# A change to a kernel

A Trainium2 kernel in raw Bass. Each change is traced through the code before it is run; then its result is given, and at the end why.

## The kernel

This version passes the check below.

~~~python
from contextlib import ExitStack
import concourse.bass as bass
from concourse import mybir
F32 = mybir.dt.float32
BF16 = mybir.dt.bfloat16
I32 = mybir.dt.int32
U32 = mybir.dt.uint32
ALU = mybir.AluOpType
ACT = mybir.ActivationFunctionType
AX = mybir.AxisListType.X
P = 128
def flamingo_block(
    nc: bass.Bass,
    x: bass.AP,
    ctx_in: bass.AP,
    attn_params: bass.AP,
    row_params: bass.AP,
    shared_w: bass.AP,
    routed_w: bass.AP,
    out: bass.AP,
):
    B, S, D = x.shape
    E = routed_w.shape[0]
    H = shared_w.shape[1] // 3
    HJ = H // P
    HALF = B // 2
    SCALE = float(D) ** -0.5
    EPS = 1e-5
    BIG = 3.0e38
    TOP = 2
    TILES = TOP * B * S // P + E - 1
    ROUTE_CONSTS = 6
    ROUND = 1.5 * 2.0 ** (23 + P.bit_length() - 1)
    GROUP = 4
    GROUPS = -(-TILES // GROUP)
    UP_RING = 4
    assert S == P and D == P and HALF * P == 512
    with ExitStack() as stack:
        def sb(name, shape, dt=F32):
            return stack.enter_context(nc.sbuf_tensor(name, shape, dt))
        def sem(name):
            return stack.enter_context(nc.semaphore(name))
        bank = [stack.enter_context(nc.psum_tensor(f"bank{i}", [P, 512], F32)) for i in range(8)]
        x_sb = sb("x_sb", [P, B, D])
        ctx_sb = sb("ctx_sb", [P, B, D])
        params = sb("params", [P, 4 * D + 2 + E])
        wo_sb, wq_sb, wk_sb, wv_sb = (params[:, m * D:(m + 1) * D] for m in range(4))
        bq_col, bv_col = params[:, 4 * D:4 * D + 1], params[:, 4 * D + 1:4 * D + 2]
        rw_sb = params[:, 4 * D + 2:4 * D + 2 + E]
        rows = sb("rows", [P, D + E + 2])
        bo_row, ebias, gains = rows[0:1, 0:D], rows[:, D:D + E], rows[:, D + E:D + E + 2]
        shared_sb = sb("shared_sb", [P, 3 * H])
        w1s, w2s = shared_sb[:, 0:H], shared_sb[:, H:2 * H]
        w3s = shared_sb[:, 2 * H:3 * H].rearrange("p (j d) -> p j d", j=HJ)
        ident = sb("ident", [P, P])
        ones_row = sb("ones_row", [1, P])
        ones_mat = sb("ones_mat", [P, P])
        bv_mat = sb("bv_mat", [P, P])
        neg_half = sb("neg_half", [P, HALF])
        expert_index = sb("expert_index", [P, E])
        half_less = sb("half_less", [1, E], BF16)
        zeros = sb("zeros", [P, D])
        ones_bf = sb("ones_bf", [P, P], BF16)
        earlier_token = sb("earlier_token", [P, P], BF16)
        expert_order = sb("expert_order", [E, 2, E])
        tile_start = sb("tile_start", [1, TILES])
        woT = sb("woT", [P, D])
        qk_w = sb("qk_w", [P, D])
        vo_w = sb("vo_w", [P, D])
        u_col = sb("u_col", [P, 1])
        tanh_g = sb("tanh_g", [P, 2])
        out_bias = sb("out_bias", [P, D])
        stats = sb("stats", [P, 2, B, 6])
        mean_var = sb("mean_var", [P, 2, B, 2])
        var_eps = sb("var_eps", [P, 2, B])
        rstd = sb("rstd", [P, 2, B])
        xn = sb("xn", [P, B, D])
        xb = sb("xb", [P, B, D])
        ctxT = sb("ctxT", [P, B, S])
        xnT = sb("xnT", [P, B, S])
        gT = sb("gT", [P, B, S])
        vo = sb("vo", [P, B, D])
        row_max = sb("row_max", [P, B])
        neg_max = sb("neg_max", [P, B])
        probs = sb("probs", [P, B, S])
        row_sum = sb("row_sum", [P, B])
        inv_sum = sb("inv_sum", [P, B])
        coef = sb("coef", [P, B])
        probsT = sb("probsT", [P, B, S])
        x2 = sb("x2", [P, B, D])
        x2n = sb("x2n", [P, B, D])
        x2nT = sb("x2nT", [P, B, S])
        scores = sb("scores", [P, B, E])
        sel = sb("sel", [P, B, E])
        top_values = sb("top_values", [P, B, 8])
        top_index = sb("top_index", [P, B, 8], U32)
        onehot = sb("onehot", [P, 2, B, E])
        chosen = sb("chosen", [P, B, E], BF16)
        padded_count = sb("padded_count", [E, P])
        picked_rank = sb("picked_rank", [P, TOP * B, E])
        slot = sb("slot", [P, TOP * B], U32)
        passed = sb("passed", [1, TILES, E])
        tile_expert_f = sb("tile_expert_f", [1, TILES])
        tile_expert = sb("tile_expert", [1, TILES], I32)
        picked_score = sb("picked_score", [P, TOP, B, E])
        gate_raw = sb("gate_raw", [P, TOP * B])
        gates = sb("gates", [P, TOP * B])
        silu_t = sb("silu_t", [P, 2, 512])
        hid = sb("hid", [P, HJ, 512])
        acc = sb("acc", [P, B, D])
        tile_w = sb("tile_w", [P, TILES, 3 * P])
        tile_x = sb("tile_x", [P, TILES, D])
        tile_xT = sb("tile_xT", [P, GROUPS, GROUP * P])
        tile_silu = sb("tile_silu", [P, 2, P])
        tile_hid = sb("tile_hid", [P, 3, P])
        tile_y = sb("tile_y", [P, TILES, D])
        picked_y = sb("picked_y", [P, TOP * B, D])
        part = sb("part", [P, B, D])
        final = sb("final", [P, B, D])
        sorted_x = nc.dram_tensor("sorted_x", [TILES * P, D], F32).ap()
        sorted_y = nc.dram_tensor("sorted_y", [TILES * P, D], F32).ap()
        params_loaded = sem("params_loaded")
        rows_loaded = sem("rows_loaded")
        ctx_loaded = [sem(f"ctx_loaded{i}") for i in range(2)]
        x_loaded = [sem(f"x_loaded{i}") for i in range(2)]
        shared_loaded = sem("shared_loaded")
        rows_zeroed = sem("rows_zeroed")
        rows_scattered = sem("rows_scattered")
        tile_x_loaded = [sem(f"tile_x_loaded{g}") for g in range(GROUPS)]
        tile_w_loaded = [sem(f"tile_w_loaded{j}") for j in range(TILES)]
        y_stored = sem("y_stored")
        y_gathered = [sem(f"y_gathered{b}") for b in range(B)]
        chosen_ready = sem("chosen_ready")
        counts_done = sem("counts_done")
        padded_ready = sem("padded_ready")
        ranks_done = sem("ranks_done")
        slot_ready = sem("slot_ready")
        tile_expert_ready = sem("tile_expert_ready")
        tile_turned = sem("tile_turned")
        tile_xT_ready = sem("tile_xT_ready")
        part_ready = sem("part_ready")
        final_ready = sem("final_ready")
        zeroed = sem("zeroed")
        consts_ready = sem("consts_ready")
        ident_ready = sem("ident_ready")
        zeros_ready = sem("zeros_ready")
        route_consts_ready = sem("route_consts_ready")
        bv_ready = sem("bv_ready")
        tanh_ready = sem("tanh_ready")
        wo_turned = sem("wo_turned")
        woT_ready = sem("woT_ready")
        fused_done = sem("fused_done")
        fused_ready = sem("fused_ready")
        bias_ready = sem("bias_ready")
        ctx_turned = sem("ctx_turned")
        ctxT_ready = sem("ctxT_ready")
        stats_ready = sem("stats_ready")
        moments_ready = sem("moments_ready")
        var_ready = sem("var_ready")
        rstd_ready = sem("rstd_ready")
        xn_ready = sem("xn_ready")
        xn_turned = sem("xn_turned")
        xnT_ready = sem("xnT_ready")
        xb_ready = sem("xb_ready")
        vo_done = sem("vo_done")
        vo_ready = sem("vo_ready")
        g_done = sem("g_done")
        g_ready = sem("g_ready")
        scores_done = sem("scores_done")
        max_ready = sem("max_ready")
        neg_ready = sem("neg_ready")
        probs_ready = sem("probs_ready")
        inv_ready = sem("inv_ready")
        coef_ready = sem("coef_ready")
        probs_turned = sem("probs_turned")
        probsT_ready = sem("probsT_ready")
        pv_done = sem("pv_done")
        x2_ready = sem("x2_ready")
        x2n_ready = sem("x2n_ready")
        x2n_turned = sem("x2n_turned")
        x2nT_ready = sem("x2nT_ready")
        logits_done = sem("logits_done")
        sigmoid_ready = sem("sigmoid_ready")
        route_step = sem("route_step")
        gates_ready = sem("gates_ready")
        up_done = sem("up_done")
        silu_ready = sem("silu_ready")
        hid_ready = sem("hid_ready")
        down_done = sem("down_done")
        acc_ready = sem("acc_ready")
        r_up_done = sem("r_up_done")
        r_silu_ready = sem("r_silu_ready")
        r_hid_ready = sem("r_hid_ready")
        r_down_done = sem("r_down_done")
        tile_y_ready = sem("tile_y_ready")
        stored = sem("stored")
        block = stack.enter_context(nc.Block())
        x_dram = x.rearrange("b s d -> s b d")
        c_dram = ctx_in.rearrange("b s d -> s b d")
        o_dram = out.rearrange("b s d -> s b d")
        def halves(h):
            return slice(h * HALF, (h + 1) * HALF)
        @block.sync
        def _(sp):
            for h in range(2):
                sp.dma_start(x_sb[:, halves(h), :], x_dram[:, halves(h), :]).then_inc(x_loaded[h], 16)
            sp.dma_start(ctx_sb[:, halves(1), :], c_dram[:, halves(1), :]).then_inc(ctx_loaded[1], 16)
            sp.dma_start(shared_sb[:, :], shared_w).then_inc(shared_loaded, 16)
            sp.wait_ge(zeros_ready, 1)
            sp.dma_start(sorted_x.rearrange("(j p) d -> p j d", p=P), zeros[:, None, :].to_broadcast([P, TILES, D]))\
              .then_inc(rows_zeroed, 16)
            sp.wait_ge(tile_expert_ready, 1)
            for j in range(TILES):
                e = sp.value_load(tile_expert[0:1, j:j + 1], min_val=0, max_val=E - 1)
                sp.dma_start(tile_w[:, j, :], routed_w[bass.ds(e, 1), :, :].rearrange("e p f -> (e p) f"))\
                  .then_inc(tile_w_loaded[j], 16)
            for g in range(GROUPS):
                lo, hi = GROUP * g, min(GROUP * (g + 1), TILES)
                sp.wait_ge(tile_y_ready, g + 1)
                sp.dma_start(sorted_y.rearrange("(j p) d -> p j d", p=P)[:, lo:hi, :], tile_y[:, lo:hi, :])\
                  .then_inc(y_stored, 16)
            for q in range(B // 2):
                sp.wait_ge(final_ready, 2 * q + 2)
                sp.dma_start(o_dram[:, 2 * q:2 * q + 2, :], final[:, 2 * q:2 * q + 2, :]).then_inc(stored, 16)
            sp.wait_ge(stored, 16 * (B // 2))
        @block.gpsimd
        def _(pool):
            pool.memset(ident[:, :], 0.0).then_inc(zeroed, 1)
            pool.wait_ge(zeroed, 1)
            pool.affine_select(out=ident[:, :], in_=ident[:, :], compare_op=ALU.not_equal, fill=1.0,
                               base=0, pattern=[[-1, P]], channel_multiplier=1).then_inc(ident_ready, 1)
            pool.memset(neg_half[:, :], -0.5).then_inc(consts_ready, 1)
            pool.memset(ones_mat[:, :], 1.0).then_inc(consts_ready, 1)
            pool.memset(ones_row[:, :], 1.0).then_inc(consts_ready, 1)
            pool.memset(zeros[:, :], 0.0).then_inc(zeros_ready, 1)
            def inverse_deviation(n, h):
                pool.wait_ge(var_ready, 2 * n + h + 1)
                pool.tensor_tensor(rstd[:, n, halves(h)], var_eps[:, n, halves(h)], neg_half[:, :], ALU.pow)\
                    .then_inc(rstd_ready, 1)
            pool.wait_ge(consts_ready, 3)
            inverse_deviation(0, 0)
            inverse_deviation(0, 1)
            pool.memset(ones_bf[:, :], 1.0).then_inc(route_consts_ready, 1)
            pool.memset(half_less[:, :], 0.5 * (P - 1)).then_inc(route_consts_ready, 1)
            pool.iota(expert_index[:, :], pattern=[[1, E]], base=0, channel_multiplier=0,
                      allow_small_or_imprecise_dtypes=True).then_inc(route_consts_ready, 1)
            pool.iota(tile_start[:, :], pattern=[[P, TILES]], base=0, channel_multiplier=0,
                      allow_small_or_imprecise_dtypes=True).then_inc(route_consts_ready, 1)
            pool.memset(earlier_token[:, :], 1.0).then_inc(zeroed, 1)
            pool.memset(expert_order[:, :, :], 1.0).then_inc(zeroed, 1)
            pool.wait_ge(zeroed, 3)
            pool.affine_select(out=earlier_token[:, :], in_=earlier_token[:, :], compare_op=ALU.is_gt, fill=0.0,
                               base=0, pattern=[[1, P]], channel_multiplier=-1).then_inc(route_consts_ready, 1)
            pool.affine_select(out=expert_order[:, :, :], in_=expert_order[:, :, :], compare_op=ALU.is_gt, fill=0.0,
                               base=0, pattern=[[1, 2], [1, E]], channel_multiplier=-1).then_inc(route_consts_ready, 1)
            pool.wait_ge(bias_ready, 1)
            for h in range(2):
                pool.wait_ge(x_loaded[h], 16)
                pool.tensor_tensor(xb[:, halves(h), :], x_sb[:, halves(h), :],
                                   out_bias[:, None, :].to_broadcast([P, HALF, D]), ALU.add).then_inc(xb_ready, 1)
            inverse_deviation(1, 0)
            inverse_deviation(1, 1)
            pool.wait_ge(rows_zeroed, 16)
            pool.wait_ge(slot_ready, 1)
            for b in range(B):
                pool.wait_ge(x2n_ready, b + 1)
                for k in range(TOP):
                    pool.indirect_dma_start(sorted_x[:, :], bass.IndirectOffsetOnAxis(slot[:, k * B + b:k * B + b + 1], 0),
                                            x2n[:, b, :], None).then_inc(rows_scattered, 16)
            pool.wait_ge(y_stored, 16 * GROUPS)
            for b in range(B):
                for k in range(TOP):
                    pool.indirect_dma_start(picked_y[:, k * B + b, :], None, sorted_y[:, :],
                                            bass.IndirectOffsetOnAxis(slot[:, k * B + b:k * B + b + 1], 0))\
                        .then_inc(y_gathered[b], 16)
        @block.scalar
        def _(act):
            act.dma_start(params[:, :], attn_params).then_inc(params_loaded, 16)
            act.dma_start(ctx_sb[:, halves(0), :], c_dram[:, halves(0), :]).then_inc(ctx_loaded[0], 16)
            act.dma_start(rows[:, :], row_params.to_broadcast([P, D + E + 2])).then_inc(rows_loaded, 16)
            nc.scalar.preload_act_table(ACT.Exp)
            act.wait_ge(rows_loaded, 16)
            nc.scalar.activation(tanh_g[:, :], gains, ACT.Tanh).then_inc(tanh_ready, 1)
            act.wait_ge(wo_turned, 1)
            nc.scalar.copy(woT[:, :], bank[0][:, 0:128]).then_inc(woT_ready, 1)
            act.wait_ge(fused_done, 1)
            nc.scalar.copy(qk_w[:, :], bank[1][:, 0:128]).then_inc(fused_ready, 1)
            nc.scalar.copy(u_col[:, :], bank[1][:, 128:129]).then_inc(fused_ready, 1)
            act.wait_ge(fused_done, 2)
            nc.scalar.copy(vo_w[:, :], bank[0][:, 128:256]).then_inc(fused_ready, 1)
            act.wait_ge(tanh_ready, 1)
            nc.scalar.mul(out_bias[:, :], bank[0][:, 256:384], tanh_g[:, 0:1]).then_inc(bias_ready, 1)
            for h in range(2):
                act.wait_ge(ctx_turned, h + 1)
                nc.scalar.copy(ctxT[:, halves(h), :], bank[2 + h][:, :].rearrange("p (b s) -> p b s", b=HALF)).then_inc(ctxT_ready, 1)
            for h in range(2):
                act.wait_ge(xn_turned, h + 1)
                nc.scalar.copy(xnT[:, halves(h), :], bank[4 + h][:, :].rearrange("p (b s) -> p b s", b=HALF)).then_inc(xnT_ready, 1)
            for h in range(2):
                act.wait_ge(neg_ready, h + 1)
                for b in range(HALF):
                    k = HALF * h + b
                    nc.scalar.activation(probs[:, k, :], bank[2 + h][:, b * S:(b + 1) * S], ACT.Exp,
                                         bias=neg_max[:, k:k + 1], scale=SCALE,
                                         accum_out=row_sum[:, k:k + 1]).then_inc(probs_ready, 1)
            for h in range(2):
                act.wait_ge(vo_done, h + 1)
                nc.scalar.copy(vo[:, halves(h), :], bank[6 + h][:, :].rearrange("p (b s) -> p b s", b=HALF)).then_inc(vo_ready, 1)
            nc.scalar.preload_act_table(ACT.Sigmoid)
            for h in range(2):
                act.wait_ge(x2n_turned, h + 1)
                nc.scalar.copy(x2nT[:, halves(h), :], bank[h][:, :].rearrange("p (b s) -> p b s", b=HALF)).then_inc(x2nT_ready, 1)
            act.wait_ge(logits_done, 1)
            nc.scalar.activation(scores[:, :, :], bank[2][:, 0:B * E].rearrange("p (b e) -> p b e", b=B), ACT.Sigmoid)\
                .then_inc(sigmoid_ready, 1)
            nc.scalar.preload_act_table(ACT.Silu)
            for k in range(2 * HJ):
                act.wait_ge(up_done, k + 1)
                if k >= 2:
                    act.wait_ge(hid_ready, k - 1)
                nc.scalar.activation(silu_t[:, k % 2, :], bank[4 + 2 * (k % 2)][:, :], ACT.Silu).then_inc(silu_ready, 1)
            act.wait_ge(rows_scattered, 16 * TOP * B)
            for g in range(GROUPS):
                lo, hi = GROUP * g, min(GROUP * (g + 1), TILES)
                act.dma_start(tile_x[:, lo:hi, :], sorted_x.rearrange("(j p) d -> p j d", p=P)[:, lo:hi, :])\
                    .then_inc(tile_x_loaded[g], 16)
            def turned(g):
                act.wait_ge(tile_turned, g + 1)
                n = P * (min(GROUP * (g + 1), TILES) - GROUP * g)
                nc.scalar.copy(tile_xT[:, g, 0:n], bank[2 + g % 2][:, 0:n]).then_inc(tile_xT_ready, 1)
            turned(0)
            turned(1)
            for j in range(TILES):
                act.wait_ge(r_up_done, j + 1)
                if j >= 2:
                    act.wait_ge(r_hid_ready, j - 1)
                nc.scalar.activation(tile_silu[:, j % 2, :], bank[4 + j % UP_RING][:, 0:P], ACT.Silu).then_inc(r_silu_ready, 1)
                if j % GROUP == 1 and j // GROUP + 2 < GROUPS:
                    turned(j // GROUP + 2)
        @block.vector
        def _(dve):
            def moments(n, src, h):
                for b in range(HALF):
                    k = HALF * h + b
                    nc.vector.bn_stats(stats[:, n, k, :], src[:, k, :]).then_inc(stats_ready, 1)
                for b in range(HALF):
                    k = HALF * h + b
                    dve.wait_ge(stats_ready, B * n + k + 1)
                    nc.vector.bn_aggr(mean_var[:, n, k, :], stats[:, n, k, :]).then_inc(moments_ready, 1)
                dve.wait_ge(moments_ready, B * n + HALF * (h + 1))
                nc.vector.tensor_scalar(var_eps[:, n, halves(h)], mean_var[:, n, halves(h), 1], EPS, None, ALU.add)\
                    .then_inc(var_ready, 1)
            def normalise(n, src, dst, h, ready):
                dve.wait_ge(rstd_ready, 2 * n + h + 1)
                for b in range(HALF):
                    k = HALF * h + b
                    nc.vector.tensor_scalar(dst[:, k, :], src[:, k, :], mean_var[:, n, k, 0:1], rstd[:, n, k:k + 1],
                                            ALU.subtract, ALU.mult).then_inc(ready, 1)
            for h in range(2):
                dve.wait_ge(x_loaded[h], 16)
                moments(0, x_sb, h)
            dve.wait_ge(params_loaded, 16)
            dve.wait_ge(consts_ready, 3)
            nc.vector.tensor_scalar(bv_mat[:, :], ones_mat[:, :], bv_col, None, ALU.mult).then_inc(bv_ready, 1)
            for h in range(2):
                dve.wait_ge(moments_ready, B)
                normalise(0, x_sb, xn, h, xn_ready)
            for h in range(2):
                dve.wait_ge(g_done, h + 1)
                dve.wait_ge(fused_ready, 3)
                nc.vector.tensor_scalar(gT[:, halves(h), :], bank[h][:, :].rearrange("p (b s) -> p b s", b=HALF),
                                        u_col[:, 0:1], None, ALU.add).then_inc(g_ready, 1)
            for h in range(2):
                dve.wait_ge(scores_done, h + 1)
                nc.vector.reduce_max(row_max[:, halves(h)], bank[2 + h][:, :].rearrange("p (b s) -> p b s", b=HALF), AX)\
                    .then_inc(max_ready, 1)
                dve.wait_ge(max_ready, h + 1)
                nc.vector.tensor_scalar(neg_max[:, halves(h)], row_max[:, halves(h)], -SCALE, None, ALU.mult).then_inc(neg_ready, 1)
            for h in range(2):
                dve.wait_ge(probs_ready, HALF * (h + 1))
                nc.vector.reciprocal(inv_sum[:, halves(h)], row_sum[:, halves(h)]).then_inc(inv_ready, 1)
                dve.wait_ge(tanh_ready, 1)
                dve.wait_ge(inv_ready, h + 1)
                nc.vector.tensor_scalar(coef[:, halves(h)], inv_sum[:, halves(h)], tanh_g[:, 0:1], None, ALU.mult).then_inc(coef_ready, 1)
                dve.wait_ge(probs_turned, h + 1)
                nc.vector.tensor_copy(probsT[:, halves(h), :], bank[4 + h][:, :].rearrange("p (b s) -> p b s", b=HALF)).then_inc(probsT_ready, 1)
            for h in range(2):
                dve.wait_ge(pv_done, h + 1)
                dve.wait_ge(coef_ready, h + 1)
                dve.wait_ge(xb_ready, h + 1)
                for b in range(HALF):
                    k = HALF * h + b
                    nc.vector.scalar_tensor_tensor(x2[:, k, :], bank[6 + h][:, b * D:(b + 1) * D], coef[:, k:k + 1],
                                                   xb[:, k, :], ALU.mult, ALU.add).then_inc(x2_ready, 1)
                dve.wait_ge(x2_ready, HALF * (h + 1))
                moments(1, x2, h)
            dve.wait_ge(moments_ready, 2 * B)
            for h in range(2):
                normalise(1, x2, x2n, h, x2n_ready)
            steps = [0]
            def step(ins):
                ins.then_inc(route_step, 1)
                steps[0] += 1
                dve.wait_ge(route_step, steps[0])
            dve.wait_ge(sigmoid_ready, 1)
            dve.wait_ge(rows_loaded, 16)
            step(nc.vector.tensor_tensor(sel[:, :, :], scores[:, :, :], ebias[:, None, :].to_broadcast([P, B, E]), ALU.add))
            for b in range(B):
                last = nc.vector.max(top_values[:, b, :], sel[:, b, :])
            step(last)
            for b in range(B):
                last = nc.vector.max_index(top_index[:, b, :], top_values[:, b, :], sel[:, b, :])
            step(last)
            dve.wait_ge(route_consts_ready, ROUTE_CONSTS)
            for k in range(TOP):
                last = nc.vector.tensor_tensor(onehot[:, k], expert_index[:, None, :].to_broadcast([P, B, E]),
                                               top_index[:, :, k:k + 1].to_broadcast([P, B, E]), ALU.is_equal)
            step(last)
            nc.vector.tensor_tensor(chosen[:, :, :], onehot[:, 0], onehot[:, 1], ALU.add).then_inc(chosen_ready, 1)
            def slots():
                dve.wait_ge(counts_done, 1)
                nc.vector.tensor_scalar(padded_count[:, :], bank[2][0:E, 128:256], ROUND, -ROUND, ALU.add, ALU.add)\
                    .then_inc(padded_ready, 1)
                dve.wait_ge(ranks_done, 1)
                step(nc.vector.tensor_tensor(picked_rank[:, :, :].rearrange("p (k b) e -> p k (b e)", k=TOP),
                                             onehot[:, :, :, :].rearrange("p k b e -> p k (b e)"),
                                             bank[3][:, None, 0:B * E].to_broadcast([P, TOP, B * E]), ALU.mult))
                with nc.allow_low_precision(reason="whole numbers below 2^24"):
                    nc.vector.reduce_sum(slot[:, :], picked_rank[:, :, :], AX).then_inc(slot_ready, 1)
                step(nc.vector.tensor_tensor(passed[:, :, :], bank[2][0:1, None, 256 + E:256 + 2 * E].to_broadcast([1, TILES, E]),
                                             tile_start[:, :, None].to_broadcast([1, TILES, E]), ALU.is_le))
                step(nc.vector.reduce_sum(tile_expert_f[:, :], passed[:, :, :], AX))
                nc.vector.tensor_scalar(tile_expert[:, :], tile_expert_f[:, :], float(E - 1), None, ALU.min).then_inc(tile_expert_ready, 1)
            def make_gates():
                step(nc.vector.tensor_tensor(picked_score[:, :, :, :].rearrange("p k b e -> p k (b e)"),
                                             onehot[:, :, :, :].rearrange("p k b e -> p k (b e)"),
                                             scores[:, :, :].rearrange("p b e -> p (b e)")[:, None, :].to_broadcast([P, TOP, B * E]), ALU.mult))
                step(nc.vector.reduce_sum(gate_raw[:, :], picked_score[:, :, :, :].rearrange("p k b e -> p (k b) e"), AX))
                nc.vector.tensor_scalar(gates[:, :], gate_raw[:, :], tanh_g[:, 1:2], None, ALU.mult).then_inc(gates_ready, 1)
            slots()
            make_gates()
            for t in range(2):
                for j in range(HJ):
                    k = HJ * t + j
                    dve.wait_ge(silu_ready, k + 1)
                    if t == 1:
                        dve.wait_ge(down_done, 1)
                    nc.vector.tensor_tensor(hid[:, j, :], silu_t[:, k % 2, :], bank[5 + 2 * (k % 2)][:, :], ALU.mult)\
                        .then_inc(hid_ready, 1)
                dve.wait_ge(down_done, t + 1)
                nc.vector.scalar_tensor_tensor(acc[:, halves(t), :], bank[t][:, :].rearrange("p (b s) -> p b s", b=HALF), tanh_g[:, 1:2],
                                               x2[:, halves(t), :], ALU.mult, ALU.add).then_inc(acc_ready, 1)
            def evacuate(g):
                n = P * (min(GROUP * (g + 1), TILES) - GROUP * g)
                dve.wait_ge(r_down_done, min(GROUP * (g + 1), TILES))
                nc.vector.tensor_copy(tile_y[:, GROUP * g:GROUP * g + n // P, :].rearrange("p j d -> p (j d)"),
                                      bank[g % 2][:, 0:n]).then_inc(tile_y_ready, 1)
            for j in range(TILES):
                dve.wait_ge(r_silu_ready, j + 1)
                if j >= 3:
                    dve.wait_ge(r_down_done, j - 2)
                nc.vector.tensor_tensor(tile_hid[:, j % 3, :], tile_silu[:, j % 2, :], bank[4 + j % UP_RING][:, P:2 * P], ALU.mult)\
                    .then_inc(r_hid_ready, 1)
                if j % GROUP == 2 and j > GROUP:
                    evacuate(j // GROUP - 1)
            evacuate(GROUPS - 1)
            dve.wait_ge(gates_ready, 1)
            dve.wait_ge(acc_ready, 2)
            for b in range(B):
                dve.wait_ge(y_gathered[b], 32)
                nc.vector.scalar_tensor_tensor(part[:, b, :], picked_y[:, b, :], gates[:, b:b + 1], acc[:, b, :],
                                               ALU.mult, ALU.add).then_inc(part_ready, 1)
                dve.wait_ge(part_ready, b + 1)
                nc.vector.scalar_tensor_tensor(final[:, b, :], picked_y[:, B + b, :], gates[:, B + b:B + b + 1], part[:, b, :],
                                               ALU.mult, ALU.add).then_inc(final_ready, 1)
        @block.tensor
        def _(pe):
            pe.wait_ge(ident_ready, 1)
            pe.wait_ge(params_loaded, 16)
            nc.tensor.transpose(bank[0][:, 0:128], wo_sb, ident[:, :]).then_inc(wo_turned, 1)
            nc.tensor.matmul(bank[1][:, 0:128], wq_sb, wk_sb, start=True, stop=True)
            nc.tensor.matmul(bank[1][:, 128:129], wk_sb, bq_col, start=True, stop=True).then_inc(fused_done, 1)
            pe.wait_ge(woT_ready, 1)
            nc.tensor.matmul(bank[0][:, 128:256], wv_sb, woT[:, :], start=True, stop=True)
            pe.wait_ge(bv_ready, 1)
            pe.wait_ge(rows_loaded, 16)
            pe.wait_ge(consts_ready, 3)
            nc.tensor.matmul(bank[0][:, 256:384], bv_mat[:, :], woT[:, :], start=True, stop=False)
            nc.tensor.matmul(bank[0][:, 256:384], ones_row[:, :], bo_row, start=False, stop=True).then_inc(fused_done, 1)
            def turn(dst, src, h, done):
                for b in range(HALF):
                    last = nc.tensor.transpose(dst[:, b * P:(b + 1) * P], src[:, HALF * h + b, :], ident[:, :])
                last.then_inc(done, 1)
            for h in range(2):
                pe.wait_ge(ctx_loaded[h], 16)
                turn(bank[2 + h], ctx_sb, h, ctx_turned)
            for h in range(2):
                pe.wait_ge(xn_ready, HALF * (h + 1))
                turn(bank[4 + h], xn, h, xn_turned)
            pe.wait_ge(fused_ready, 3)
            pe.wait_ge(bias_ready, 1)
            for h in range(2):
                pe.wait_ge(xnT_ready, h + 1)
                nc.tensor.matmul(bank[h][:, :], qk_w[:, :], xnT[:, halves(h), :], start=True, stop=True).then_inc(g_done, 1)
            for h in range(2):
                pe.wait_ge(g_ready, h + 1)
                for b in range(HALF):
                    k = HALF * h + b
                    last = nc.tensor.matmul(bank[2 + h][:, b * P:(b + 1) * P], gT[:, k, :], ctxT[:, k, :], start=True, stop=True)
                last.then_inc(scores_done, 1)
            for h in range(2):
                pe.wait_ge(ctxT_ready, h + 1)
                for b in range(HALF):
                    last = nc.tensor.matmul(bank[6 + h][:, b * P:(b + 1) * P], ctxT[:, HALF * h + b, :], vo_w[:, :], start=True, stop=True)
                last.then_inc(vo_done, 1)
            for h in range(2):
                pe.wait_ge(probs_ready, HALF * (h + 1))
                turn(bank[4 + h], probs, h, probs_turned)
            for h in range(2):
                pe.wait_ge(probsT_ready, h + 1)
                pe.wait_ge(vo_ready, h + 1)
                for b in range(HALF):
                    k = HALF * h + b
                    last = nc.tensor.matmul(bank[6 + h][:, b * P:(b + 1) * P], probsT[:, k, :], vo[:, k, :], start=True, stop=True)
                last.then_inc(pv_done, 1)
            for h in range(2):
                pe.wait_ge(x2n_ready, HALF * (h + 1))
                turn(bank[h], x2n, h, x2n_turned)
            for h in range(2):
                pe.wait_ge(x2nT_ready, h + 1)
                for b in range(HALF):
                    k = HALF * h + b
                    last = nc.tensor.matmul(bank[2][:, k * E:(k + 1) * E], x2nT[:, k, :], rw_sb, start=True, stop=True)
            last.then_inc(logits_done, 1)
            def count():
                pe.wait_ge(chosen_ready, 1)
                for b in range(B):
                    nc.tensor.matmul(bank[2][0:E, 128:256], chosen[:, b, :], ones_bf[:, :], start=(b == 0), stop=False)
                last = nc.tensor.matmul(bank[2][0:E, 128:256], half_less[:, :], ones_bf[0:1, :], start=False, stop=True)
                last.then_inc(counts_done, 1)
                nc.tensor.matmul(bank[3][:, 0:B * E], earlier_token[:, :], chosen[:, :, :], start=True, stop=False, skip_group_check=True)
                for b in range(B - 1):
                    nc.tensor.matmul(bank[3][:, (b + 1) * E:B * E], ones_bf[:, :],
                                     chosen[:, b:b + 1, :].to_broadcast([P, B - 1 - b, E]), start=False, stop=False,
                                     skip_group_check=True)
            def rank():
                pe.wait_ge(padded_ready, 1)
                nc.tensor.matmul(bank[3][:, 0:B * E].rearrange("p (b e) -> p b e", b=B), padded_count[:, :],
                                 expert_order[:, 0:1, :].to_broadcast([E, B, E]), start=False, stop=True, skip_group_check=True)
                nc.tensor.matmul(bank[2][:, 256:256 + 2 * E], padded_count[:, :], expert_order[:, :, :].rearrange("p a e -> p (a e)"),
                                 start=True, stop=True).then_inc(ranks_done, 1)
            pe.wait_ge(shared_loaded, 16)
            for t in range(2):
                for j in range(HJ):
                    k = HJ * t + j
                    if k == 2:
                        count()
                        rank()
                    if k >= 2:
                        pe.wait_ge(hid_ready, k - 1)
                    a = bank[4 + 2 * (k % 2)]
                    u = bank[5 + 2 * (k % 2)]
                    xt = x2nT[:, halves(t), :]
                    nc.tensor.matmul(a[:, :], w1s[:, j * P:(j + 1) * P], xt, start=True, stop=True)
                    nc.tensor.matmul(u[:, :], w2s[:, j * P:(j + 1) * P], xt, start=True, stop=True).then_inc(up_done, 1)
                pe.wait_ge(hid_ready, HJ * (t + 1))
                for b in range(HALF):
                    for j in range(HJ):
                        last = nc.tensor.matmul(bank[t][:, b * P:(b + 1) * P], hid[:, j, b * P:(b + 1) * P], w3s[:, j, :],
                                                start=(j == 0), stop=(j == HJ - 1))
                last.then_inc(down_done, 1)
            def turn_tiles(g):
                lo, hi = GROUP * g, min(GROUP * (g + 1), TILES)
                pe.wait_ge(tile_x_loaded[g], 16)
                if g >= 2:
                    pe.wait_ge(tile_xT_ready, g - 1)
                for j in range(lo, hi):
                    last = nc.tensor.transpose(bank[2 + g % 2][:, (j - lo) * P:(j - lo + 1) * P], tile_x[:, j, :], ident[:, :])
                last.then_inc(tile_turned, 1)
            def up(j):
                pe.wait_ge(tile_w_loaded[j], 16)
                pe.wait_ge(tile_xT_ready, j // GROUP + 1)
                if j >= UP_RING:
                    pe.wait_ge(r_hid_ready, j - UP_RING + 1)
                xt = tile_xT[:, j // GROUP, (j % GROUP) * P:(j % GROUP + 1) * P]
                dst = bank[4 + j % UP_RING]
                nc.tensor.matmul(dst[:, 0:P], tile_w[:, j, 0:P], xt, start=True, stop=True)
                nc.tensor.matmul(dst[:, P:2 * P], tile_w[:, j, P:2 * P], xt, start=True, stop=True).then_inc(r_up_done, 1)
            def down(j):
                g = j // GROUP
                pe.wait_ge(r_hid_ready, j + 1)
                if j % GROUP == 0 and g >= 2:
                    pe.wait_ge(tile_y_ready, g - 1)
                nc.tensor.matmul(bank[g % 2][:, (j % GROUP) * P:(j % GROUP + 1) * P], tile_hid[:, j % 3, :],
                                 tile_w[:, j, 2 * P:3 * P], start=True, stop=True).then_inc(r_down_done, 1)
            turn_tiles(0)
            turn_tiles(1)
            pe.wait_ge(acc_ready, 2)
            for j in range(TILES):
                up(j)
                if j % GROUP == 2 and j // GROUP + 2 < GROUPS:
                    turn_tiles(j // GROUP + 2)
                if j >= 2:
                    down(j - 2)
            down(TILES - 2)
            down(TILES - 1)
_INS = ['x', 'ctx_1024']
def kernel(**inputs):
    import numpy as _np
    import concourse.bacc as _bacc
    from concourse import mybir as _mybir
    from concourse.bass_utils import run_bass_kernel_spmd as _run
    nc = _bacc.Bacc("TRN2", target_bir_lowering=False, num_devices=1)
    arrays, args = {}, []
    for name in _INS:
        a = _np.ascontiguousarray(inputs[name])
        arrays[f"in_{name}_dram"] = a
        args.append(nc.dram_tensor(f"in_{name}_dram", a.shape, _mybir.dt.from_np(a.dtype), kind="ExternalInput").ap())
    w = {k.split("_", 1)[-1]: _np.asarray(v) for k, v in inputs.items()}
    s3 = w["ffn_shared_w3"][0]
    d = s3.shape[1]
    packed = {
        "attn_params": _np.concatenate([w["xattn_Wo"], w["xattn_Wq"], w["xattn_Wk"], w["xattn_Wv"], w["xattn_bq"][:, None],
                                        w["xattn_bv"][:, None], w["ffn_router_w"]], axis=1),
        "row_params": _np.concatenate([w["xattn_bo"], w["ffn_expert_bias"], _np.asarray(inputs["g_xattn"]),
                                       _np.asarray(inputs["g_ffn"])])[None, :],
        "shared_w": _np.concatenate([w["ffn_shared_w1"][0], w["ffn_shared_w2"][0],
                                     s3.reshape(-1, d, d).transpose(1, 0, 2).reshape(d, -1)], axis=1),
        "routed_w": _np.concatenate([w["ffn_routed_w1"], w["ffn_routed_w2"], w["ffn_routed_w3"]], axis=2),
    }
    for name, a in packed.items():
        arrays[f"in_{name}_dram"] = a
        args.append(nc.dram_tensor(f"in_{name}_dram", a.shape, _mybir.dt.from_np(a.dtype), kind="ExternalInput").ap())
    shape = inputs["x"].shape
    args.append(nc.dram_tensor("out_0_dram", shape, _mybir.dt.float32, kind="ExternalOutput").ap())
    flamingo_block(nc, *args)
    r = _run(nc, [arrays], core_ids=[0])
    return r.results[0]["out_0_dram"]
~~~

## The check

Each version is built for the chip and then run in the instruction-level simulator with its race detector on. The run must end, and the outputs must be finite and agree with the reference within bounds. A version can fail by a data race, a semaphore race, a deadlock, NaN or inf, wrong values, a read of memory that it has not written, or a refusal by the build. The simulator fills memory that was never written with NaN and refuses most reads of bytes that still belong to an earlier tile.

## Change 1, to the kernel above

~~~diff
--- before.py
+++ after.py
@@ -89,7 +89,11 @@
         probsT = sb("probsT", [P, B, S])
         x2 = sb("x2", [P, B, D])
         x2n = sb("x2n", [P, B, D])
+        x2T = sb("x2T", [P, B, S])
         x2nT = sb("x2nT", [P, B, S])
+        shift = sb("shift", [P, B])
+        router_c = sb("router_c", [P, E])
+        logits = sb("logits", [P, B, E])
         scores = sb("scores", [P, B, E])
         sel = sb("sel", [P, B, E])
         top_values = sb("top_values", [P, B, 8])
@@ -176,6 +180,12 @@
         probsT_ready = sem("probsT_ready")
         pv_done = sem("pv_done")
         x2_ready = sem("x2_ready")
+        x2_turned = sem("x2_turned")
+        x2T_ready = sem("x2T_ready")
+        router_sum_done = sem("router_sum_done")
+        router_ready = sem("router_ready")
+        logits_ready = sem("logits_ready")
+        shift_ready = sem("shift_ready")
         x2n_ready = sem("x2n_ready")
         x2n_turned = sem("x2n_turned")
         x2nT_ready = sem("x2nT_ready")
@@ -308,11 +318,17 @@
                 nc.scalar.copy(vo[:, halves(h), :], bank[6 + h][:, :].rearrange("p (b s) -> p b s", b=HALF)).then_inc(vo_ready, 1)
             nc.scalar.preload_act_table(ACT.Sigmoid)
             for h in range(2):
+                act.wait_ge(x2_turned, h + 1)
+                nc.scalar.copy(x2T[:, halves(h), :], bank[h][:, :].rearrange("p (b s) -> p b s", b=HALF)).then_inc(x2T_ready, 1)
+            act.wait_ge(logits_ready, 1)
+            nc.scalar.activation(scores[:, :, :], logits[:, :, :], ACT.Sigmoid).then_inc(sigmoid_ready, 1)
+            act.wait_ge(shift_ready, 1)
+            for b in range(B):
+                nc.scalar.activation(x2n[:, b, :], x2[:, b, :], ACT.Identity, bias=shift[:, b:b + 1],
+                                     scale=rstd[:, 1, b:b + 1]).then_inc(x2n_ready, 1)
+            for h in range(2):
                 act.wait_ge(x2n_turned, h + 1)
                 nc.scalar.copy(x2nT[:, halves(h), :], bank[h][:, :].rearrange("p (b s) -> p b s", b=HALF)).then_inc(x2nT_ready, 1)
-            act.wait_ge(logits_done, 1)
-            nc.scalar.activation(scores[:, :, :], bank[2][:, 0:B * E].rearrange("p (b e) -> p b e", b=B), ACT.Sigmoid)\
-                .then_inc(sigmoid_ready, 1)
             nc.scalar.preload_act_table(ACT.Silu)
             for k in range(2 * HJ):
                 act.wait_ge(up_done, k + 1)
@@ -365,6 +381,9 @@
             for h in range(2):
                 dve.wait_ge(moments_ready, B)
                 normalise(0, x_sb, xn, h, xn_ready)
+            dve.wait_ge(router_sum_done, 1)
+            nc.vector.scalar_tensor_tensor(router_c[:, :], bank[1][:, 256:256 + E], -1.0 / D, rw_sb, ALU.mult, ALU.add)\
+                .then_inc(router_ready, 1)
             for h in range(2):
                 dve.wait_ge(g_done, h + 1)
                 dve.wait_ge(fused_ready, 3)
@@ -392,11 +411,15 @@
                     k = HALF * h + b
                     nc.vector.scalar_tensor_tensor(x2[:, k, :], bank[6 + h][:, b * D:(b + 1) * D], coef[:, k:k + 1],
                                                    xb[:, k, :], ALU.mult, ALU.add).then_inc(x2_ready, 1)
+            for h in range(2):
                 dve.wait_ge(x2_ready, HALF * (h + 1))
                 moments(1, x2, h)
-            dve.wait_ge(moments_ready, 2 * B)
-            for h in range(2):
-                normalise(1, x2, x2n, h, x2n_ready)
+            dve.wait_ge(logits_done, 1)
+            dve.wait_ge(rstd_ready, 4)
+            nc.vector.tensor_tensor(logits[:, :, :], bank[2][:, 0:B * E].rearrange("p (b e) -> p b e", b=B),
+                                    rstd[:, 1, :, None].to_broadcast([P, B, E]), ALU.mult).then_inc(logits_ready, 1)
+            nc.vector.scalar_tensor_tensor(shift[:, :], mean_var[:, 1, :, 0], -1.0, rstd[:, 1, :], ALU.mult, ALU.mult)\
+                .then_inc(shift_ready, 1)
             steps = [0]
             def step(ins):
                 ins.then_inc(route_step, 1)
@@ -417,6 +440,13 @@
                                                top_index[:, :, k:k + 1].to_broadcast([P, B, E]), ALU.is_equal)
             step(last)
             nc.vector.tensor_tensor(chosen[:, :, :], onehot[:, 0], onehot[:, 1], ALU.add).then_inc(chosen_ready, 1)
+            def share(k):
+                t, j = k // HJ, k % HJ
+                dve.wait_ge(silu_ready, k + 1)
+                if t == 1:
+                    dve.wait_ge(down_done, 1)
+                nc.vector.tensor_tensor(hid[:, j, :], silu_t[:, k % 2, :], bank[5 + 2 * (k % 2)][:, :], ALU.mult)\
+                    .then_inc(hid_ready, 1)
             def slots():
                 dve.wait_ge(counts_done, 1)
                 nc.vector.tensor_scalar(padded_count[:, :], bank[2][0:E, 128:256], ROUND, -ROUND, ALU.add, ALU.add)\
@@ -427,6 +457,7 @@
                                              bank[3][:, None, 0:B * E].to_broadcast([P, TOP, B * E]), ALU.mult))
                 with nc.allow_low_precision(reason="whole numbers below 2^24"):
                     nc.vector.reduce_sum(slot[:, :], picked_rank[:, :, :], AX).then_inc(slot_ready, 1)
+                share(0)
                 step(nc.vector.tensor_tensor(passed[:, :, :], bank[2][0:1, None, 256 + E:256 + 2 * E].to_broadcast([1, TILES, E]),
                                              tile_start[:, :, None].to_broadcast([1, TILES, E]), ALU.is_le))
                 step(nc.vector.reduce_sum(tile_expert_f[:, :], passed[:, :, :], AX))
@@ -438,15 +469,13 @@
                 step(nc.vector.reduce_sum(gate_raw[:, :], picked_score[:, :, :, :].rearrange("p k b e -> p (k b) e"), AX))
                 nc.vector.tensor_scalar(gates[:, :], gate_raw[:, :], tanh_g[:, 1:2], None, ALU.mult).then_inc(gates_ready, 1)
             slots()
-            make_gates()
             for t in range(2):
                 for j in range(HJ):
                     k = HJ * t + j
-                    dve.wait_ge(silu_ready, k + 1)
-                    if t == 1:
-                        dve.wait_ge(down_done, 1)
-                    nc.vector.tensor_tensor(hid[:, j, :], silu_t[:, k % 2, :], bank[5 + 2 * (k % 2)][:, :], ALU.mult)\
-                        .then_inc(hid_ready, 1)
+                    if k >= 1:
+                        share(k)
+                    if k == 1:
+                        make_gates()
                 dve.wait_ge(down_done, t + 1)
                 nc.vector.scalar_tensor_tensor(acc[:, halves(t), :], bank[t][:, :].rearrange("p (b s) -> p b s", b=HALF), tanh_g[:, 1:2],
                                                x2[:, halves(t), :], ALU.mult, ALU.add).then_inc(acc_ready, 1)
@@ -494,11 +523,13 @@
             for h in range(2):
                 pe.wait_ge(ctx_loaded[h], 16)
                 turn(bank[2 + h], ctx_sb, h, ctx_turned)
+            nc.tensor.matmul(bank[1][:, 256:256 + E], ones_mat[:, :], rw_sb, start=True, stop=True).then_inc(router_sum_done, 1)
             for h in range(2):
                 pe.wait_ge(xn_ready, HALF * (h + 1))
                 turn(bank[4 + h], xn, h, xn_turned)
             pe.wait_ge(fused_ready, 3)
             pe.wait_ge(bias_ready, 1)
+            pe.wait_ge(router_ready, 1)
             for h in range(2):
                 pe.wait_ge(xnT_ready, h + 1)
                 nc.tensor.matmul(bank[h][:, :], qk_w[:, :], xnT[:, halves(h), :], start=True, stop=True).then_inc(g_done, 1)
@@ -524,14 +555,17 @@
                     last = nc.tensor.matmul(bank[6 + h][:, b * P:(b + 1) * P], probsT[:, k, :], vo[:, k, :], start=True, stop=True)
                 last.then_inc(pv_done, 1)
             for h in range(2):
+                pe.wait_ge(x2_ready, HALF * (h + 1))
+                turn(bank[h], x2, h, x2_turned)
+            for h in range(2):
+                pe.wait_ge(x2T_ready, h + 1)
+                for b in range(HALF):
+                    k = HALF * h + b
+                    last = nc.tensor.matmul(bank[2][:, k * E:(k + 1) * E], x2T[:, k, :], router_c[:, :], start=True, stop=True)
+            last.then_inc(logits_done, 1)
+            for h in range(2):
                 pe.wait_ge(x2n_ready, HALF * (h + 1))
                 turn(bank[h], x2n, h, x2n_turned)
-            for h in range(2):
-                pe.wait_ge(x2nT_ready, h + 1)
-                for b in range(HALF):
-                    k = HALF * h + b
-                    last = nc.tensor.matmul(bank[2][:, k * E:(k + 1) * E], x2nT[:, k, :], rw_sb, start=True, stop=True)
-            last.then_inc(logits_done, 1)
             def count():
                 pe.wait_ge(chosen_ready, 1)
                 for b in range(B):
@@ -549,19 +583,20 @@
                                  expert_order[:, 0:1, :].to_broadcast([E, B, E]), start=False, stop=True, skip_group_check=True)
                 nc.tensor.matmul(bank[2][:, 256:256 + 2 * E], padded_count[:, :], expert_order[:, :, :].rearrange("p a e -> p (a e)"),
                                  start=True, stop=True).then_inc(ranks_done, 1)
+            count()
             pe.wait_ge(shared_loaded, 16)
             for t in range(2):
                 for j in range(HJ):
                     k = HJ * t + j
-                    if k == 2:
-                        count()
-                        rank()
                     if k >= 2:
                         pe.wait_ge(hid_ready, k - 1)
                     a = bank[4 + 2 * (k % 2)]
                     u = bank[5 + 2 * (k % 2)]
                     xt = x2nT[:, halves(t), :]
+                    pe.wait_ge(x2nT_ready, t + 1)
                     nc.tensor.matmul(a[:, :], w1s[:, j * P:(j + 1) * P], xt, start=True, stop=True)
+                    if k == 0:
+                        rank()
                     nc.tensor.matmul(u[:, :], w2s[:, j * P:(j + 1) * P], xt, start=True, stop=True).then_inc(up_done, 1)
                 pe.wait_ge(hid_ready, HJ * (t + 1))
                 for b in range(HALF):
~~~

### Trace

1. Hunks in order.
- Buffers `x2T`, `shift`, `router_c`, `logits` are added.
- Semaphores `x2_turned`, `x2T_ready`, `router_sum_done`, `router_ready`, `logits_ready`, `shift_ready` are added.
- ScalarE copies `x2T` from banks 0 and 1, takes the sigmoid from `logits`, and writes `x2n` itself.
- VectorE makes `router_c` from bank 1 columns 256:256+E, runs both x2 halves before the moments, and makes `logits` (bank 2) and `shift`.
- `share(k)` is split out. `share(0)` sits inside `slots()`, and `make_gates()` follows k = 1.
- TensorE adds the column sum into bank 1, transposes x2, takes the logits from x2T, moves `count()` before the shared loop, and puts `rank()` between the two matmuls of k = 0.

2. Values. `HALF * P == 512` gives HALF = 4 and B = 8. `ones_mat` against `rw_sb` yields the column sum of the router weights in every partition. `router_c` is weight minus sum/D, so x2 @ `router_c` equals (x2 − mean) @ weight. Multiplying by `rstd[:, 1, :, None]` gives the old logits. `shift` is −mean·rstd, and ScalarE computes `func(scale * in + bias)`, which is (x2 − mean)·rstd. The algebra closes.

3. Operands. `router_c` reads one PSUM tensor and one SBUF tensor. `logits` does the same. `shift` reads two SBUF tensors, both from partition 0. `bias=shift[:, b:b + 1]` and `scale=rstd[:, 1, b:b + 1]` are [P,1]. All are legal. The growth is about 4.4 KiB per partition, mostly `x2T`, and the total is not formed because H is not printed.

4. Who writes the inputs of the new column sum? TensorE has passed `pe.wait_ge(params_loaded, 16)` and `pe.wait_ge(consts_ready, 3)`, so both operands are written.

5. Is bank 1 free when the column sum writes it? Its other users are `matmul(bank[1][:, 0:128], wq_sb, wk_sb...)` and `matmul(bank[1][:, 128:129]...).then_inc(fused_done, 1)`. ScalarE then does `act.wait_ge(fused_done, 1)`, `copy(qk_w[:, :], bank[1][:, 0:128])` and `copy(u_col[:, :], bank[1][:, 128:129])`, raising `fused_ready` to 1 and 2. The old TensorE next touched bank 1 at the `g_done` matmul, behind `pe.wait_ge(fused_ready, 3)`.

6. The new matmul `bank[1][:, 256:256 + E]` stands before that wait. TensorE's waits up to it are `ident_ready` 1, `params_loaded` 16, `woT_ready` 1, `bv_ready` 1, `rows_loaded` 16, `consts_ready` 3, and `ctx_loaded[0]`, `ctx_loaded[1]` at 16. Does any of these follow the two ScalarE copies? `woT_ready` comes from the ScalarE copy just before them. `ctx_loaded[0]` comes from a DMA which ScalarE issues at its start, and `ctx_loaded[1]` from the sync queue. `bv_ready` comes from VectorE, which has not waited on ScalarE's fused copies. None does.

7. Hence the column sum may run while ScalarE reads bank 1 columns 0:129. The columns are disjoint, but the partitions and the bank are shared. The Trainium skill's "PSUM — Partial Sum Buffer" says a TensorE write and a ScalarE read of one bank × quadrant collide even at different columns, and that the hardware does not arbitrate. The eight ctx transposes in between only make overlap less likely in time; they are no dependency.

8. A second pair in that bank: VectorE reads 256:256+E after `dve.wait_ge(router_sum_done, 1)`, and before the `fused_ready` wait in its g loop. At that point VectorE has passed the xn normalisation, which depends on GpSimd and not on ScalarE. So the VectorE read is also unordered with ScalarE's reads of bank 1. Two readers on different engines collide too. `router_ready` orders only the later g matmul behind VectorE's read.

9. Does `start=True` on the column sum harm data? It clears bits over bank 1, not bytes, and the earlier groups there are finished. The values of `qk_w` and `u_col` would stay right without a collision.

10. Banks 0, 1 and 2 later. The x2 transposes into bank h follow `probsT_ready`, which VectorE raises after its gT reads. The x2n transposes into bank h follow `x2T_ready` 1 and 2, awaited in the logits loop. Logits into bank 2 follow ScalarE's exponentials through `probs_ready` 4 and 8. `count()` writes bank 2 after `chosen_ready`, which follows VectorE's read of the logits. The second write, at columns 256 on, follows `padded_ready`. These are ordered.

11. Deadlock, first trip. VectorE issues all eight x2, then the moments, then waits `logits_done`. TensorE needs `x2_ready` 4 and 8, and `x2T_ready` from ScalarE, which has finished the vo copies. GpSimd raises `rstd_ready` to 4 from `var_ready` 4. Then come `logits_ready`, the sigmoid, `shift_ready`, eight x2n (`x2n_ready` 1..8), the transposes and `count()`. At k = 0 TensorE waits `x2nT_ready` 1, writes bank 4, and `rank()` waits `padded_ready`. VectorE reaches that after `counts_done` without needing any `silu_ready`. Then `ranks_done`, `up_done` 1, `silu_ready` 1 and `share(0)` follow. At k = 2 TensorE waits `hid_ready` 1, which `share(0)` gives. For k = HJ, `x2nT_ready` 2 is met and `share` waits `down_done` 1. No cycle appears.

12. Does `passed` after `share(0)` still read bank 2 safely? `turn_tiles(0)` comes after TensorE's waits on `hid_ready` 2·HJ, and every `share` past the first follows `passed` on VectorE. With `hid_ready` at 2·HJ ≥ 2, the read is finished. `make_gates` at k = 1 uses `onehot` and `scores`, which nothing overwrites. The down matmuls into bank t follow `x2nT_ready` t+1.

13. Scatter. GpSimd waits `x2n_ready` b + 1, now counted by ScalarE alone in its FIFO order, so tile b is written. `shift` is read after `shift_ready` 1, and its moments were awaited inside `moments(1, x2, 1)`. This closes.

14. Weighing: the only fault is in bank 1, where the new column sum and the `router_c` read have no order with ScalarE's `qk_w` and `u_col` copies. Values would probably stay right if timing kept them apart, but the missing order holds on every schedule. The forecast is a data race as a PSUM bank conflict; the doubt is whether the detector counts disjoint columns of one bank.

Verdict before the run: it fails with a data race (chance of passing: 20 in 100).

### Result

The version failed with a data race.

~~~text
PsumBankConflict: PSUM bank conflict (core 0): PE WRITE(bank1) and the earlier Activation READ(bank1) both use PSUM bank 1, partitions 0-31, and nothing orders them: the earlier instruction is Activation instruction #7 and engine PE is only synchronized with Activation instructions through #5.
Prior Instruction I-671 : ACT TensorCopy out=[dt.float32@u_col_set:[[1, 128], [1, 1]]] in=[dt.float32@bank1_set+128:[[512, 128], [1, 1]]]  update:S[fused_ready]++1
Current Instruction I-1213 :  PE Matmult out=[dt.float32@bank1_set+256:[[512, 128], [1, 16]]] in=[dt.float32@params_set+514:[[530, 128], [1, 16]], dt.float32@ones_mat_set:[[128, 128], [1, 128]]] start_tensor_calc=True stop_tensor_calc=True tile_size=(128, 128) tile_position=(0, 0)  update:S[router_sum_done]++1
  F
~~~

## Trying a fix

Steps 6 and 7 found this: the PE write at `bank1_set+256` is the column sum, and the Activation read at +128 is the `u_col` copy, instruction #7, while PE is synchronized only through #5. A repair must put the `fused_ready` wait before the sum, which also orders step 8's VectorE read.

~~~diff
--- before.py
+++ after.py
@@ -524,9 +524,9 @@
                 pe.wait_ge(ctx_loaded[h], 16)
                 turn(bank[2 + h], ctx_sb, h, ctx_turned)
+            pe.wait_ge(fused_ready, 3)
             nc.tensor.matmul(bank[1][:, 256:256 + E], ones_mat[:, :], rw_sb, start=True, stop=True).then_inc(router_sum_done, 1)
             for h in range(2):
                 pe.wait_ge(xn_ready, HALF * (h + 1))
                 turn(bank[4 + h], xn, h, xn_turned)
-            pe.wait_ge(fused_ready, 3)
             pe.wait_ge(bias_ready, 1)
             pe.wait_ge(router_ready, 1)
~~~

Count 3 follows both bank 1 copies, so the column sum and, through `router_sum_done`, the `router_c` read come after them. No cycle arises: ScalarE raises `fused_ready` to 3 from `fused_done` 2, which TensorE has already issued, before any ctx copy. The wait still precedes the g matmuls. The remaining risk is a later fault or a routing choice altered by rounding in the logits; bank reuse farther on looks ordered, so a pass is expected. Chance of passing: 87 in 100.

The patched version passed the check.

The run confirms that `fused_ready` 3 ahead of the sum ends the conflict, and no hidden fault showed; the patched version was not run on a chip. The patch cures the fault and keeps the change. It gives up overlap of the xn transposes with ScalarE's fused copies. Bank 1 needs only count 2, since the third increment is the `vo_w` copy from bank 0. By the code, moving the sum to just below the wait's old place, still ahead of the `router_ready` wait, would also do; below that wait it would deadlock. The try's "must" is too strong: bank 6 has no earlier user, so by the code the sum and its read could use that bank without the moved wait.

## Why change 1 failed

The rule goes by bank and partitions, not by columns: the message reports the pair so, and the Trainium skill's PSUM page states it for bank × quadrant. Before the change, TensorE's next bank 1 write, the g matmul of h = 1, stood behind the `fused_ready` wait.

On a chip harm is possible whenever the accesses overlap: the page gives `PSUM_COLLISION`, status 1004, and wrong read data. That overlap was not run.

The trace in hindsight. The forecast before the change's run was right, and steps 6 and 7 decided it. Step 3 is off: "about 4.4 KiB per partition". With E = 16, as the message's operand shapes show, the buffers take 4096 + 32 + 64 + 512 = 4704 bytes, about 4.6 KiB; nothing hangs on it. The result settles step 14's doubt: the checker does count disjoint columns of one bank. Step 8's second pair is supported by the code but is not in the message; the patched version orders it too, as VectorE's read follows the sum.

To carry over. When a matmul is added into spare columns of a PSUM bank, list every other engine's access to that bank in the quadrants the matmul writes. For each, find a wait ahead of the new matmul on TensorE that follows the access, or a wait ahead of the access that follows the matmul. Do the same for the instruction that reads the result; free columns give no protection.
